# A change to a kernel

A Trainium2 kernel in raw Bass. Each change is traced through the code before it is run; then its result is given, and at the end why.

## The inputs

From the reference program:

~~~python
kernel_name = 'mk_xattn_ffn_d1_seqx_r4_8b2873'
~~~

The reference program's inputs, by name, type and shape:

~~~text
x: float32 [32, 128, 256]
ctx_768: float32 [32, 128, 192]
L0_xattn_Wq: float32 [256, 256]
L0_xattn_bq: float32 [256]
L0_xattn_Wk: float32 [192, 256]
L0_xattn_bk: float32 [256]
L0_xattn_Wv: float32 [192, 256]
L0_xattn_bv: float32 [256]
L0_xattn_Wo: float32 [256, 256]
L0_xattn_bo: float32 [256]
L0_ffn_clip_x: float32 [1]
L0_ffn_clip_down: float32 [1]
L0_ffn_w_gate: float32 [704, 256]
L0_ffn_w_up: float32 [704, 256]
L0_ffn_w_down: float32 [256, 704]
~~~

## The kernel

This version passes the check below. Parts that the changes do not touch are left out, as marked.

~~~python
import math
from contextlib import ExitStack
import concourse.bass as bass
from concourse import mybir
F32 = mybir.dt.float32
BF16 = mybir.dt.bfloat16
I16 = mybir.dt.int16
ALU = mybir.AluOpType
ACT = mybir.ActivationFunctionType
AX = mybir.AxisListType
P = 128
B, S, C = 32, 128, 256
# ... lines 13 to 16 left out
M6 = 6
LASTM = I - 5 * P
KC = C // P
# ... lines 20 to 25 left out
G = 4
GT = G * P
NG = B // G
LATE = B - 1
BEGIN, END = -6, B - 1
class Ix:
    def __init__(self, c, i=None, n=B):
# ... lines 33 to 42 left out
    def count(self, per=1, more=1):
# ... lines 44 to 55 left out
def wait(eng, sem, value):
    if not isinstance(value, int) or value > 0:
        eng.wait_ge(sem, value)
# ... lines 59 to 61 left out
def xattn_ffn(nc, x, ctxT, Wq, Wk, Wv, Wo, vectors, w_gate, w_up, w_down, consts, out):
    with ExitStack() as stack:
        def sb(name, shape, dt=F32):
            return stack.enter_context(nc.sbuf_tensor(name, shape, dt))
# ... lines 66 to 69 left out
        X = sb("X", [P, B, C])
        consts_sb = sb("consts_sb", [P, P + 4])
        ident = consts_sb[:, 0:P]
        headmask = consts_sb[:, P:P + 4]
        evenodd = sb("evenodd", [P, 2])
        own_rows = sb("own_rows", [P, 2])
        spare_row = sb("spare_row", [P, KC, 2])
        ident_bf = sb("ident_bf", [P, P], BF16)
        ones = sb("ones", [P, P])
        vectors_sb = sb("vectors_sb", [P, 2 + KC + C])
# ... lines 80 to 82 left out
        clip_exp = sb("clip_exp", [P, 2])
        sigq = sb("sigq", [P, 2])
        minus_half = sb("minus_half", [P, 1])
        Z = sb("Z", [P, B, C])
        ZMAX = sb("ZMAX", [P, B])
        down_diag = sb("down_diag", [P, KC, P])
        wdmax = sb("wdmax", [P, KC, 3])
        wgT = sb("wgT", [P, KC, M6 * P], BF16)
        wuT = sb("wuT", [P, KC, M6 * P], BF16)
        wdT = sb("wdT", [P, M6, C], BF16)
        wd5 = sb("wd5", [P, 2, C], BF16)
        wscale = sb("wscale", [P, 3, M6])
        winv = sb("winv", [P, 3, M6])
        small = sb("small", [P, 16])
        round_sb = sb("round_sb", [P, 2])
        eps_sb = sb("eps_sb", [P, 1])
# ... lines 99 to 117 stand in the diff
            "dve_hq dve_y dve_xr dve_xqT dve_res xqT_in "
            "pool_clip act_exp act_neg act_km act_xt act_v act_q act_misc act_w16 act_wT act_xr act_silu act_silu5 "
            "act_up act_h1 act_xqT "
            "pool_init pool_less1 pool_less2 pool_eps1 pool_rs1 pool_ka xh_done pool_bo pool_attn pool_eps2 pool_rs2 z_done "
            "pool_h pool_y pool_xc "
            "pe_small pe_wT pe_xqT pe_gate pe_up pe_shared pe_y").split()}
        with ExitStack() as phase_a:
            def sba(name, shape, dt=F32):
                return phase_a.enter_context(nc.sbuf_tensor(name, shape, dt))
            ctx = [sba(f"ctx{k}", [P, 2, S]) for k in range(2)]
            wq = sba("wq", [P, KC, C])
            wk = sba("wk", [P, 2, C])
            wv = sba("wv", [P, 2, C])
            wo = sba("wo", [P, KC, C])
            stats1 = sba("stats1", [P, 6])
            stats2 = sba("stats2", [P, 6])
# ... lines 134 to 155 left out
            wg_f = sba("wg_f", [P, M6, C])
            wu_f = sba("wu_f", [P, M6, C])
            wg_i = sba("wg_i", [P, M6, C], I16)
            wu_i = sba("wu_i", [P, M6, C], I16)
            wg_q = sba("wg_q", [P, M6, C], BF16)
            wu_q = sba("wu_q", [P, M6, C], BF16)
        Hb = sb("Hb", [P, NG, 5, GT])
        Hb5 = sb("Hb5", [P, NG // 2, GT])
        with ExitStack() as phase_b:
            def sbb(name, shape, dt=F32):
                return phase_b.enter_context(nc.sbuf_tensor(name, shape, dt))
            wd_f = sbb("wd_f", [P, KC, M6 * P])
            wd_i = sbb("wd_i", [P, KC, M6 * P], I16)
            wd_q = sbb("wd_q", [P, KC, M6 * P], BF16)
            xs16 = [sbb(f"xs16{k}", [P, G, C], I16) for k in range(2)]
            xs = [sbb(f"xs{k}", [P, KC, G, P], BF16) for k in range(2)]
            xqT = [sbb(f"xqT{k}", [P, KC, GT], BF16) for k in range(4)]
            upc = [sbb(f"upc{k}", [P, GT]) for k in range(3)]
        h16 = [sb(f"h16{k}", [P, 5, GT], I16) for k in range(2)]
        h165 = sb("h165", [P, GT], I16)
        hq = [sb(f"hq{k}", [P, 5, GT], BF16) for k in range(2)]
        hq5 = [sb(f"hq5{k}", [P, GT], BF16) for k in range(2)]
        y = [[sb(f"y{k}{h}", [P, 2, C]) for h in range(2)] for k in range(2)]
        TENANTS = {
            "A": [("T0", 0, "act_neg", 4, 1), ("PV", -1, "dve_o", 1, 1)],
            "B": [("T1", 0, "act_neg", 4, 2), ("K", 2, "act_km", 2, 2)],
# ... lines 182 to 184 left out
        BANK_M, BANK_XT, BANK_WO, BANK_SPARE = [ps_s[:, k, :] for k in range(4)]
# ... lines 186 to 194 left out
        def down_load(eng):
            wd = w_down.rearrange("(k p) i -> p k i", p=P)
            eng.dma_start(wd_f[:, :, 0:I], wd).then_inc(s["wd_in"], 16)
            eng.dma_start(wd_f[:, :, I:I + LASTM], wd[:, :, 5 * P:I]).then_inc(s["wd_in"], 16)
        WEIGHT_CHUNKS = [[(kind, m) for m in ms] for kind in range(3) for ms in ((0, 1, 2, 3), (4, 5))]
        def turned(n):
            bank, emptied, count = ((BANK_XT, "dve_max", B), (BANK_SPARE, "dve_max", B),
                                    (BANK_C[:, :], "dve_neg", 2), (BANK_D[:, :], "dve_neg", 2),
                                    (BANK_M, "dve_o", B - 1), (BANK_SPARE, "act_wT", 2))[n]
            return bank.bitcast(BF16), emptied, count
# ... lines 205 to 213 left out
        STRIPS = [bank[:, :] for bank in ps_g]
# ... lines 215 to 217 left out
        def up_read(i):
            g, m = divmod(i, 5)
            if m in GP[g % 2]:
                return "act_up", gp_count(g) + GP[g % 2].index(m) + 1
            return "dve_h", 5 * g - gp_count(g) + OWN[g % 2].index(m) + 1
        def multiplied(g, m):
            if m in GP[g % 2]:
                return "pool_h", gp_count(g) + GP[g % 2].index(m) + 1
            return "dve_h", 5 * g - gp_count(g) + OWN[g % 2].index(m) + 1
        def one(ap):
            return ap.rearrange("p (o t) -> p o t", o=1)
        def hidden(g, m):
            return Hb[:, g, m, :] if m < 5 else Hb5[:, g // 2, :]
        def group(ap, g):
            return ap[:, G * g:G * (g + 1), :]
# ... lines 233 to 239 left out
        def _(eng):
            def load_x(b):
                wait(eng, s[f"x{b.par}_in"], (b - 2).pair_count(16, 16))
                eng.dma_start(b.of(X), b.rows(x).rearrange("o t c -> t o c")).then_inc(s[f"x{b.par}_in"], 16)
            def load_wo():
                rows = Wo.rearrange("(c k v e d) n -> c e v d k n", c=2, k=2, v=2, e=2)
                for c in range(2):
                    for e in range(2):
                        for v in range(2):
                            at = 64 * c + 32 * e + 16 * v
                            eng.dma_start(wo[at:at + 16, :, :], rows[c, e, v]).then_inc(s["wo_in"], 16)
            def load_ctx(b):
                wait(eng, s["pe_v"], (b - 2).count())
                src = b.rows(ctxT)
                eng.dma_start(ctx[b.par][:, 0:1, :], src[:, 0:P, :].rearrange("o c t -> c o t")) \
                   .then_inc(s[f"ctx{b.par}_in"], 16)
                eng.dma_start(ctx[b.par][0:CK2, 1:2, :], src[:, P:CK, :].rearrange("o c t -> c o t")) \
                   .then_inc(s[f"ctx{b.par}_in"], 16)
            def step(b):
# ... lines 259 to 264 left out
                if b.i is None and b.c == 0:
                    gate_or_up_load(eng, w_up, wu_f, "wu_in")
# ... lines 267 to 276 left out
            gate_or_up_load(eng, w_gate, wg_f, "wg_in")
            load_x(Ix(5))
            batch_steps(step)
            for g in range(1, NG):
                eng.wait_ge(s["pool_xc"], g)
                if g > 1:
                    eng.wait_ge(s["xqT_in"], 16 * (g - 1))
                if g >= 4:
                    eng.wait_ge(s["pe_up"], 5 * (g - 3))
                    eng.wait_ge(s["pe_shared"], (g - 4) // 2 + 1)
                eng.dma_start_transpose(xqT[g % 4][:, :, :].rearrange("p k (t r) -> p (k t) r", r=P),
                                        xs[g % 2][:, :, :, :].rearrange("p k t r -> p (k t r)")) \
                   .then_inc(s["xqT_in"], 16)
            for g in range(NG):
                for half in range(2):
                    if (g, half) == (NG - 1, 1):
                        break
                    added = "dve_res" if half or g == NG - 1 else "pool_y"
# ... lines 295 to 306 stand in the diff
                for _ in range(times):
                    eng.matmul(bank[:, :], stationary, moving, start=True, stop=True)
            eng.wait_ge(s["pool_init"], 2)
            keep_busy(BANK_A, ones[:, :], vaug[0][:, :, :].rearrange("p h d -> p (h d)"), 2)
            keep_busy(BANK_A[:, 0:P], ones[:, :], ones[:, :], 1)
            eng.wait_ge(s["consts_in"], 16)
            eng.wait_ge(s["dve_init"], 2)
            def tenant(b, name, bank):
                chain = TENANTS[bank]
                at, step = [t[0] for t in chain].index(name), b
                while True:
                    at -= 1
                    if at < 0:
                        at, step = len(chain) - 1, step - 1
                        if step.i is None and step.c < BEGIN:
# ... lines 322 to 327 left out
            def project_keys(b):
# ... lines 329 to 331 left out
                tenant(b, "K", "B")
                if n.i is None and n.c == 0:
                    eng.wait_ge(s["wk_in"], 32)
# ... lines 335 to 341 left out
            def project_queries(b):
# ... lines 343 to 346 left out
                if n.i is None and n.c == 0:
                    eng.wait_ge(s["wq_in"], 16)
# ... lines 349 to 354 left out
            def project_values(b):
# ... lines 356 to 359 left out
                if n.i is None and n.c == 0:
                    eng.wait_ge(s["wv_in"], 32)
# ... lines 362 to 364 left out
            def turn_rows(b, bank=BANK_XT):
# ... lines 366 to 369 left out
                for c in range(KC):
                    mm = eng.transpose(bank[:, c * P:(c + 1) * P], xh[n.par][:, c * P:(c + 1) * P], ident[:, :])
                mm.then_inc(s["pe_xt"], 1)
            def project_out(m, bank=BANK_WO):
                if not m.there():
                    return
                if m.i is None and m.c == 0:
                    eng.wait_ge(s["wo_in"], 128)
                wait(eng, s["dve_at"], m.count())
                for k in range(KC):
                    mm = eng.matmul(bank[:, 0:C], attnT[:, k, :], wo[:, k, :],
                                    start=(k == 0), stop=(k == KC - 1))
                mm.then_inc(s["pe_wo"], 1)
            def scores(b):
# ... lines 384 to 392 left out
                for c in range(KC):
                    for w in range(4):
                        rows = slice(32 * w, 32 * w + 32)
                        mm = eng.matmul(ps_s[:, w, 2 * c * P:2 * (c + 1) * P], qT[b.par][rows, c, :],
# ... lines 397 to 407 left out
            def shifted_scores(b):
# ... lines 409 to 414 left out
                for w, bank in enumerate("ABCD"):
                    tenant(b, f"T{w}", bank)
                for c in range(KC):
                    for e in range(2):
                        for w, bank in enumerate(STRIPS):
                            rows, j = slice(32 * w, 32 * w + 32), 2 * c + e
                            mm = eng.matmul(bank[:, j * P:(j + 1) * P], ka[b.par][rows, c, e, :], qa[rows, c, e, :],
# ... lines 422 to 432 left out
            def weigh_tiles(m, tiles, bank):
                strips = bank.rearrange("p (k n v t) -> p k v n t", k=2, n=4, v=2)
# ... lines 435 to 440 left out
            def turn_weights(n):
                kind = WEIGHT_CHUNKS[n][0][0]
                eng.wait_ge(s["dve_wq"], kind + 1)
                bank, emptied, count = turned(n)
                eng.wait_ge(s[emptied], count)
                for at, (kind, m) in enumerate(WEIGHT_CHUNKS[n]):
                    for k in range(KC):
                        src = wd_q[:, k, m * P:(m + 1) * P] if kind == 2 \
                            else (wg_q, wu_q)[kind][:, m, k * P:(k + 1) * P]
                        mm = eng.transpose(bank[:, (at * KC + k) * P:(at * KC + k + 1) * P], src, ident_bf[:, :])
                mm.then_inc(s["pe_wT"], 1)
            def spread_down_scale():
                eng.wait_ge(s["dve_wscale"], 4)
                for k in range(KC):
                    mm = eng.matmul(ps_t[1][:, k * P:(k + 1) * P], ones[:, :], down_diag[:, k, :],
# ... lines 456 to 505 left out
            batch_steps(step)
            last_batches()
            def keep_busy_between(bank, w, times):
                keep_busy(bank, w[:, 1, 0:P], w[:, 0:2, 0:C], times)
            keep_busy_between(BANK_A, wg_q, 8)
            eng.wait_ge(s["act_wT"], 5)
            spread_max(eng, 1)
            keep_busy_between(BANK_A, wg_q, 6)
            def turn_x(tiles):
                bank = (ps_o if tiles[0] == 0 else BANK_C[:, :]).bitcast(BF16)
                eng.wait_ge(s["dve_xc"], 1 + tiles[0] // 2)
                for k in range(KC):
                    for t in tiles:
                        mm = eng.transpose(bank[:, k * GT + t * P:k * GT + (t + 1) * P],
                                           xs[0][:, k, t, :], ident_bf[:, :])
                mm.then_inc(s["pe_xqT"], 1)
# ... lines 522 to 534 stand in the diff
                mm.then_inc(s["pe_up"], 1)
            def shared_gate_up(g):
                wait(eng, s["act_silu5"], g // 2)
                wait(eng, s["dve_hs"], g // 2)
                cols = slice(5 * P, I)
                for even_gate in (True, False):
                    for k in range(KC):
                        for half in range(2):
                            rows = slice(LASTM * half, LASTM * half + LASTM)
                            gates = (half == 0) == even_gate
                            mm = eng.matmul(ps_t[0 if gates else 1][rows, :], (wgT if gates else wuT)[:, k, cols],
                                            xqT[(g - 1 + half) % 4][:, k, :], start=(k == 0), stop=(k == KC - 1))
                mm.then_inc(s["pe_shared"], 1)
            turn_x((0, 1))
            turn_x((2, 3))
            eng.wait_ge(s["act_wT"], 6)
            for g in range(NG):
                if g == 0:
                    eng.wait_ge(s["act_xqT"], 1)
                    eng.wait_ge(s["dve_xqT"], 1)
                else:
                    eng.wait_ge(s["xqT_in"], 16 * g)
                for m in range(5):
                    gate_up(g, m)
                    if m == 0 and g % 2:
                        shared_gate_up(g)
            eng.wait_ge(s["act_silu5"], NG // 2)
            keep_busy_between(BANK_C, wgT, 10)
            eng.wait_ge(s["dve_hs"], NG // 2)
            spread_down_scale()
            keep_busy_between(BANK_C, wgT, 5)
            spread_max(eng, 2)
            keep_busy_between(BANK_C, wgT, 6)
            eng.wait_ge(s["act_misc"], 2)
# ... lines 569 to 575 stand in the diff
                        to = bank[:, t * C:(t + 1) * C]
                        if (g, half, t) == (NG - 1, 1, 1):
                            eng.wait_ge(s["dve_y"], 2 * NG - 3)
                            to = ps_gate[0][:, 0:C]
                        for m in range(5):
                            eng.matmul(to, hq[g % 2][:, m, tok], wdT[:, m, :], start=(m == 0), stop=False)
                        mm = eng.matmul(to, hq5[g // 2 % 2][:, tok], wd5[:, g % 2, :], start=False, stop=True)
                        if t == 1 or (g, half) == (NG - 1, 1):
                            mm.then_inc(s["pe_y"], 1)
        @block.scalar
        def _(eng):
            for dst, src, landed in ((consts_sb[:, :], consts, "consts_in"),
                                     (wk[:, 0, :], Wk[0:P, :], "wk_in"),
                                     (wk[0:CK2 + 1, 1, :], Wk[P:CK + 1, :], "wk_in"),
                                     (wq[:, :, :], Wq.rearrange("(k p) n -> p k n", p=P), "wq_in"),
                                     (vectors_sb[:, :], vectors, "vectors_in")):
                eng.dma_start(dst, src).then_inc(s[landed], 16)
            eng.wait_ge(s["pool_init"], 3)
            eng.activation(small[:, 9:10], eps_sb[:, :], ACT.Exp)
            eng.dma_start(wv[:, 0, :], Wv[0:P, :]).then_inc(s["wv_in"], 16)
            eng.dma_start(wv[0:CK2 + 1, 1, :], Wv[P:CK + 1, :]).then_inc(s["wv_in"], 16)
            def negative(b, w):
                if b.there():
                    wait(eng, s["pe_st"], b.count())
                    wait(eng, s["pe_pv"], (b - 2).count())
                    eng.activation(pT[b.par][:, w, :], STRIPS[w], ACT.Relu, scale=-1.0).then_inc(s["act_neg"], 1)
            def exps(b, half):
                if b.there():
                    tiles = pT[b.par][:, 2 * half:2 * half + 2, :]
                    wait(eng, s["act_neg"], b.count(4, 2 * half + 2))
                    eng.activation(tiles, tiles, ACT.Exp, scale=-1.0).then_inc(s["act_exp"], 1)
            def halves(bank):
                return bank[:, 0:C].rearrange("p (k t) -> p k t", k=KC)
            def queries(n):
                wait(eng, s["pe_q"], n.count())
                if n.i is None and n.c == 0:
                    eng.wait_ge(s["vectors_in"], 16)
# ... lines 613 to 617 left out
            def values(b):
# ... lines 619 to 622 left out
                eng.copy(vaug[b.par][:, :, 0:D], BANK_D[:, 0:C].rearrange("p (h d) -> p h d", h=H)) \
                   .then_inc(s["act_v"], 1)
            def keys(n):
# ... lines 626 to 629 left out
                for e in range(2):
                    eng.activation(km[n.par][:, :, e, :], halves(BANK_B), ACT.Copy, scale=evenodd[:, e:e + 1]) \
                       .then_inc(s["act_km"], 1)
            def rows(n, bank=BANK_XT):
                wait(eng, s["pe_xt"], n.count())
                wait(eng, s["pe_q"], (n - 1).count())
                eng.copy(xhT[:, :, :], halves(bank)).then_inc(s["act_xt"], 1)
# ... lines 637 to 654 left out
            def scale_weights(kind, at):
                eng.wait_ge(s["dve_wscale"], kind + 1)
                src, dst = ((wg_f, wg_i), (wu_f, wu_i), (wd_f, wd_i))[kind]
                if kind == 2:
                    act = eng.activation(dst[:, at // 3, :], src[:, at // 3, :], ACT.Copy,
                                         scale=winv[:, kind, at // 3:at // 3 + 1])
                else:
                    for m in range(at, at + 3):
                        act = eng.activation(dst[:, m, :], src[:, m, :], ACT.Copy, scale=winv[:, kind, m:m + 1])
                if at == 3:
                    act.then_inc(s["act_w16"], 1)
            def copy_weights(n):
# ... lines 667 to 669 left out
                src = turned(n)[0][:, 0:chunks * C]
                if kind == 2:
                    dst, src = wdT[:, m:m + chunks, :], src.rearrange("p (m c) -> p m c", m=chunks)
                    eng.copy(dst, src).then_inc(s["act_wT"], 1)
                else:
                    dst = (wgT, wuT)[kind][:, :, m * P:(m + chunks) * P]
                    eng.copy(dst.rearrange("p k (m i) -> p k m i", m=chunks),
                             src.rearrange("p (m k i) -> p k m i", m=chunks, k=KC)).then_inc(s["act_wT"], 1)
            def steps(b):
                step(b)
                if b.i is None and b.c == 2:
                    eng.activation(clip_exp[:, :], clip_sb[:, :], ACT.Exp, scale=-1.0).then_inc(s["act_misc"], 1)
            def last_batches():
# ... lines 683 to 691 left out
                eng.activation(small[:, 8:9], round_sb[:, 0:1], ACT.Silu)
# ... lines 693 to 696 left out
                eng.copy(wd5[0:LASTM, 0, :], wdT[0:LASTM, 5, :])
                eng.copy(wd5[LASTM:, 1, :], wdT[LASTM:, 5, :]).then_inc(s["act_misc"], 1)
            batch_steps(steps)
            last_batches()
            def round_x(g):
                if g == 0:
                    eng.activation(xs16[0][:, 0:2, :], Z[:, 0:2, :], ACT.Copy, scale=small[:, 3:4]) \
                       .then_inc(s["act_xr"], 1)
                    eng.wait_ge(s["pe_xqT"], 1)
                    eng.copy(xqT[0][:, :, 0:2 * P], ps_o.bitcast(BF16).rearrange("p (k t) -> p k t", k=KC)[:, :, 0:2 * P]) \
                       .then_inc(s["act_xqT"], 1)
                elif g < NG:
                    if g == 2:
                        eng.wait_ge(s["dve_xc"], 2)
                    wait(eng, s["pool_xc"], g - 2)
                    eng.activation(xs16[g % 2][:, :, :], group(Z, g), ACT.Copy, scale=small[:, 3:4]) \
                       .then_inc(s["act_xr"], 1)
            def silu(g, m):
                i = 5 * g + m
                eng.wait_ge(s["pe_gate"], 5 * g + m + 1)
                eng.activation(hidden(g, m), ps_gate[i % 2][:, :], ACT.Silu, scale=gate_scale[:, m:m + 1]) \
                   .then_inc(s["act_silu"], 1)
                if m in GP[g % 2]:
                    nth = gp_count(g) + GP[g % 2].index(m)
# ... lines 721 to 727 stand in the diff
            eng.wait_ge(s["dve_scales"], 2)
            for g in range(NG):
                silu(g, 0)
                if g % 2:
                    round_x(g + 2)
                    eng.wait_ge(s["pe_shared"], g // 2 + 1)
                    eng.activation(hidden(g, 5), ps_t[0][:, :], ACT.Silu, scale=gate_scale[:, 5:6]) \
                       .then_inc(s["act_silu5"], 1)
                silu(g, 1)
                if g % 2 == 0:
                    round_x(g + 2)
                silu(g, 2)
                silu(g, 3)
                silu(g, 4)
# ... lines 742 to 757 stand in the diff
            fills = [(ones[:, :], 1.0), (vaug[0][:, :, :], 1.0), (eps_sb[:, :], EPS), (minus_half[:, :], -0.5),
                     (vaug[1][:, :, :], 1.0), (round_sb[:, 0:1], ROUND), (round_sb[:, 1:2], 0.0), (HMAX[:, :, :], 0.0), (wd5[:, :, :], 0.0),
                     (shifts[:, :], 0.0)]
            for dst, value in fills:
                eng.memset(dst, value).then_inc(s["pool_init"], 1)
            eng.wait_ge(s["pool_init"], NINIT)
            def spare_keys(n):
                wait(eng, s["act_km"], n.count(2, 2))
                wait(eng, s["pe_st"], (n - 2).count())
                row = spare_row[:, :, :].rearrange("p c (e o) -> p c e o", o=1).broadcast_to([P, KC, 2, S])
                eng.tensor_tensor(ka[n.par][:, :, :, :], km[n.par][:, :, :, :], row, ALU.add).then_inc(s["pool_ka"], 1)
            def clip(b):
                if b.there():
                    tiles = pT[b.par][:, 0:2, :]
                    wait(eng, s["act_exp"], b.count(2, 1))
                    eng.tensor_scalar(tiles, tiles, 2.0, FLOOR, ALU.min, ALU.max).then_inc(s["pool_clip"], 1)
            def step(b):
                n, m = b + 3, b - 4
                if b.c < B:
                    clip(b - 1)
                own_n = n.there() and (n.i is not None or n.c > 0)
                own_m = m.there() and (m.i is not None or m.c < B - 2)
                if n.there():
                    wait(eng, s["dve_mv1"], n.count())
                    eng.tensor_tensor(vareps1[:, :], mv1[n.par][:, 1:2], eps_sb[:, :], ALU.add) \
# ... lines 783 to 787 left out
                if m.there():
                    wait(eng, s["dve_mv2"], m.count())
                    eng.tensor_tensor(vareps2[:, :], mv2[m.par][:, 1:2], eps_sb[:, :], ALU.add) \
# ... lines 791 to 796 left out
                if divided.there() and (b.i is not None or b.c < B + 1):
                    wait(eng, s["dve_rc"], divided.count())
                    wait(eng, s["dve_at"], (divided - 1).count())
                    inv = rc[:, :].rearrange("p (h o) -> p h o", o=1).broadcast_to([P, H, D])
                    eng.tensor_tensor(attn[:, :, :], o32[:, :, 0:D], inv, ALU.mult).then_inc(s["pool_attn"], 1)
# ... lines 802 to 811 left out
                if own_n:
# ... lines 813 to 815 left out
                    eng.tensor_scalar(xh[n.par][:, :], X[:, n.c, :], less1[:, 0:1], rstd1[:, 0:1],
                                      ALU.add, ALU.mult).then_inc(s["xh_done"], 1)
                if own_m:
                    wait(eng, s["pool_rs2"], m.count())
                    wait(eng, s["pool_less2"], m.count())
                    eng.tensor_scalar(Z[:, m.c, :], X[:, m.c, :], less2[:, 0:1], rstd2[:, 0:1],
                                      ALU.add, ALU.mult).then_inc(s["z_done"], 1)
                if n.there():
                    if n.i is None and n.c == 0:
                        eng.wait_ge(s["vectors_in"], 16)
                        eng.wait_ge(s["xh_done"], 1)
                    eng.tensor_tensor(n.of(X), n.of(X), bo_sb[:, :, :], ALU.add).then_inc(s["pool_bo"], 1)
# ... lines 828 to 832 left out
            for b in range(LATE, B + 2):
                step(Ix(b))
            for m, vareps, rstd in ((B - 2, vareps2, rstd2), (B - 1, vareps1, rstd1)):
                eng.wait_ge(s["dve_mv2"], m + 1)
                eng.tensor_tensor(vareps[:, :], mv2[m % 2][:, 1:2], eps_sb[:, :], ALU.add).then_inc(s["pool_eps2"], 1)
                eng.wait_ge(s["pool_eps2"], m + 1)
                if m == B - 2:
                    eng.wait_ge(s["z_done"], m)
                eng.tensor_tensor(rstd[:, :], vareps[:, :], minus_half[:, :], ALU.pow).then_inc(s["pool_rs2"], 1)
            def clip_x(g):
                if g < NG:
# ... lines 844 to 852 left out
            for g in range(NG):
                if g % 2:
                    clip_x(g + 2)
                for nth, m in enumerate(GP[g % 2], gp_count(g)):
                    eng.wait_ge(s["act_silu"], 5 * g + m + 1)
                    eng.wait_ge(s["act_up"], nth + 1)
                    eng.tensor_tensor(hidden(g, m), hidden(g, m), upc[nth % 3][:, :], ALU.mult).then_inc(s["pool_h"], 1)
                    if m == 1 and g % 2 == 0:
                        clip_x(g + 2)
            for g in range(NG - 1):
                eng.wait_ge(s["dve_y"], 2 * g + 1)
                yb = y[g % 2][0][:, :, :]
                eng.tensor_tensor(yb, yb, X[:, G * g:G * g + 2, :], ALU.add).then_inc(s["pool_y"], 1)
        @block.vector
        def _(eng):
            for k in range(2):
                eng.memset(ctx[k][CK2:CK2 + 1, 1, :], 1.0).then_inc(s["dve_init"], 1)
            def row_max(b):
                if b.there():
                    wait(eng, s["pe_s"], b.count())
                    eng.tensor_reduce(mx[:, :, :], ps_s[:, :, :].rearrange("p w (j t) -> p w j t", j=4),
                                      AX.X, ALU.max).then_inc(s["dve_max"], 1)
            def clamp_max(b):
                if b.there():
# ... lines 877 to 880 left out
                    to = shifts[:, 16:].rearrange("p (e w r) -> p w r e", e=2, w=4)[:, :, 0:KC, :]
                    eng.tensor_scalar(to, mx[:, :, :].rearrange("p w (c e) -> p w c e", c=KC), CLAMP, LOW - CLAMP,
                                      ALU.min, ALU.max).then_inc(s["dve_m"], 1)
            def shifted_rows(b):
                if b.there():
# ... lines 886 to 890 left out
                    for e in range(2):
                        shift = BANK_M[:, e * P:(e + 1) * P].rearrange("p (o t) -> p o t", o=1).broadcast_to([P, KC, P])
                        rows = eng.scalar_tensor_tensor(out=qa[:, :, e, :], in0=qT[b.par][:, :, :],
                                                        scalar=own_rows[:, e:e + 1], in1=shift,
                                                        op0=ALU.mult, op1=ALU.add)
# ... lines 896 to 911 left out
            small_step = chained("dve_small")
            def weight_max(kind, m):
                if m == 0:
                    landed, count = (("wg_in", 48), ("wu_in", 48), ("wd_in", 32))[kind]
                    eng.wait_ge(s[landed], count)
                if kind == 2:
                    to, w = wdmax[:, m // 3, m % 3:m % 3 + 1], wd_f[:, m // 3, m % 3 * C:(m % 3 + 1) * C]
                else:
                    to, w = wscale[:, kind, m:m + 1], (wg_f, wu_f)[kind][:, m, :]
                largest_of_rows = eng.tensor_reduce(to, w, AX.X, ALU.max, apply_absolute_value=True)
# ... lines 922 to 926 left out
                rows = KC if kind == 2 else M6
                sc, inv = wscale[:, kind, 0:rows], winv[:, kind, 0:rows]
                if kind == 2:
                    weight_step(eng.tensor_reduce(sc, wdmax[:, :, :], AX.X, ALU.max))
                weight_step(eng.tensor_scalar(sc, sc, 1.0 / QMAX, None, ALU.mult))
                eng.reciprocal(inv, sc).then_inc(s["dve_wscale"], 1)
                if kind == 2:
                    for k in range(KC):
                        diag = eng.tensor_scalar(down_diag[:, k, :], ident[:, :], wscale[:, 2, k:k + 1],
                                                 None, ALU.mult)
                    diag.then_inc(s["dve_wscale"], 1)
            def turn_heads(m, bank=BANK_A[:, :]):
# ... lines 939 to 942 left out
                eng.transpose(o32[:, :, :].rearrange("p h r -> p (h r)"), bank).then_inc(s["dve_o"], 1)
                wait(eng, s["dve_o"], m.count())
                eng.reciprocal(rc[:, :], o32[:, :, D]).then_inc(s["dve_rc"], 1)
# ... lines 946 to 952 left out
            def normalise(to, rows, mv, rstd, finished):
                eng.tensor_scalar(to, rows, mv[:, 0:1], rstd[:, 0:1], ALU.subtract, ALU.mult) \
                   .then_inc(s[finished], 1)
            def step(b):
# ... lines 957 to 962 left out
                if (n - 1).there():
                    eng.bn_aggr(mv1[(n - 1).par][:, :], stats1[:, :]).then_inc(s["dve_mv1"], 1)
                    if n.i is None and n.c == 1:
                        eng.wait_ge(s["consts_in"], 16)
                        eng.tensor_tensor(evenodd[:, :], headmask[:, 0:2], headmask[:, 2:4], ALU.add) \
                           .then_inc(s["dve_init"], 1)
                        for e in range(2):
                            row = 16 * (1 - e)
                            spare = ident[:, :].rearrange("p (w r) -> p r w", w=4)[:, row:row + KC, :]
                            eng.tensor_reduce(spare_row[:, :, e], spare, AX.X, ALU.add).then_inc(s["dve_init"], 1)
                        eng.wait_ge(s["dve_init"], 5)
                        eng.tensor_scalar(own_rows[:, :], evenodd[:, :], D ** 0.5, None, ALU.mult)
                        eng.tensor_scalar(spare_row[:, :, :], spare_row[:, :, :], -1.0, None, ALU.mult) \
                           .then_inc(s["dve_init"], 1)
                        eng.wait_ge(s["pool_rs1"], 1)
                        normalise(xh[0][:, :], X[:, 0, :], mv1[0], rstd1, "xh_done")
# ... lines 979 to 989 left out
                if m.there():
                    wait(eng, s["pe_wo"], m.count())
                    wait(eng, s["pool_bo"], m.count())
                    xb = m.of(X)
                    eng.tensor_tensor(xb, BANK_WO[:, 0:C].rearrange("p (o c) -> p o c", o=1), xb, ALU.add) \
# ... lines 995 to 1000 left out
                if (b - 5).there():
                    wait(eng, s["z_done"], (b - 5).count())
                    eng.tensor_reduce((b - 5).of(ZMAX), (b - 5).of(Z), AX.X, ALU.max,
                                      apply_absolute_value=True).then_inc(s["dve_zmax"], 1)
                if m.there():
                    eng.bn_stats(stats2[:, :].rearrange("p (o c) -> p o c", o=1), m.of(X)).then_inc(s["dve_st2"], 1)
                if n.there():
                    eng.bn_stats(stats1[:, :].rearrange("p (o c) -> p o c", o=1), n.of(X)).then_inc(s["dve_st1"], 1)
            def whole_weights(n):
                eng.wait_ge(s["act_w16"], n + 1)
                src, dst = ((wg_i, wg_q), (wu_i, wu_q), (wd_i, wd_q))[n]
                eng.tensor_copy(dst[:, :, :], src[:, :, :]).then_inc(s["dve_wq"], 1)
            def steps(b):
# ... lines 1014 to 1019 left out
                if b.i is None and b.c == 3:
                    eng.tensor_copy(ident_bf[:, :], ident[:, :]).then_inc(s["dve_init"], 1)
                    eng.wait_ge(s["act_misc"], 1)
                    small_step(eng.tensor_scalar(clip_exp[:, :], clip_exp[:, :], 1.0, None, ALU.add))
                    small_step(eng.reciprocal(sigq[:, :], clip_exp[:, :]))
                    small_step(eng.tensor_scalar(sigq[:, :], sigq[:, :], 1.0 / QMAX, None, ALU.mult))
            def residual(m, bank):
                wait(eng, s["pe_wo"], m.count())
                wait(eng, s["pool_bo"], m.count())
                xb = m.of(X)
                eng.tensor_tensor(xb, bank[:, 0:C].rearrange("p (o c) -> p o c", o=1), xb, ALU.add) \
                   .then_inc(s["dve_x1"], 1)
            def statistics(m):
                eng.wait_ge(s["dve_x1"], m.count())
                eng.wait_ge(s["dve_mv2"], (m - 1).count())
                eng.bn_stats(stats2[:, :].rearrange("p (o c) -> p o c", o=1), m.of(X)).then_inc(s["dve_st2"], 1)
            def moments(m):
                eng.wait_ge(s["dve_st2"], m.count())
                eng.wait_ge(s["z_done"], min(m.c - 1, B - 2))
                eng.wait_ge(s["pool_eps2"], m.c - 1)
                eng.bn_aggr(mv2[m.par][:, :], stats2[:, :]).then_inc(s["dve_mv2"], 1)
            def largest_z(m, n=1):
                eng.tensor_reduce(ZMAX[:, m.c:m.c + n], Z[:, m.c:m.c + n, :], AX.X, ALU.max,
                                  apply_absolute_value=True).then_inc(s["dve_zmax"], 1)
            def last_batches():
# ... lines 1045 to 1064 left out
                for half in range(2):
                    heads, cols = slice(8 * half, 8 * half + 8), slice(C * half, C * half + C)
                    k = slice(half, half + 1)
# ... lines 1068 to 1071 left out
                    eng.reciprocal(late_rc[:, heads], late_o[:, heads, D]).then_inc(s["dve_rc"], 1)
                    eng.wait_ge(s["dve_rc"], b.count(1, 1 + half))
                    inv = late_rc[:, heads].rearrange("p (h o) -> p h o", o=1).broadcast_to([P, 8, D])
                    eng.tensor_tensor(late_attn[:, heads, :], late_o[:, heads, 0:D], inv, ALU.mult) \
# ... lines 1076 to 1090 left out
                for m, rstd in ((b - 1, rstd2), (b, rstd1)):
                    eng.wait_ge(s["pool_rs2"], m.count())
                    normalise(Z[:, m.c, :], X[:, m.c, :], mv2[m.par], rstd, "z_done")
                eng.wait_ge(s["z_done"], B)
# ... lines 1095 to 1097 left out
            eng.wait_ge(s["dve_zmax"], B - 3)
            small_step(eng.tensor_reduce(small[:, 0:1], ZMAX[:, :], AX.X, ALU.max))
            eng.tensor_scalar(spread_diag[:, :], ident[:, :], small[:, 0:1], None, ALU.mult).then_inc(s["dve_part"], 1)
            eng.wait_ge(s["pe_small"], 1)
            small_step(eng.tensor_reduce(small[:, 1:2], ps_o[:, 256:256 + P], AX.X, ALU.max))
            small_step(eng.tensor_scalar(small[:, 2:3], small[:, 1:2], sigq[:, 0:1], None, ALU.mult))
            eng.reciprocal(small[:, 3:4], small[:, 2:3]).then_inc(s["dve_scales"], 1)
            def clip_first_x():
                eng.wait_ge(s["dve_scales"], 1)
                eng.tensor_scalar(xs16[0][:, 2:4, :], Z[:, 2:4, :], small[:, 3:4], None, ALU.mult) \
                   .then_inc(s["dve_xr"], 1)
                for half in range(2):
                    bs = slice(2 * half, 2 * half + 2)
# ... lines 1111 to 1117 left out
                eng.tensor_copy(xqT[0][:, :, 2 * P:], turned_x[:, :, 2 * P:]).then_inc(s["dve_xqT"], 1)
            def largest(g, m, n=1):
                if g < 0:
                    return
                if m < 5:
                    for chunk in range(m, m + n):
                        done, count = multiplied(g, chunk)
                        eng.wait_ge(s[done], count)
                    to = HMAX[:, m:m + n, g]
                else:
                    eng.wait_ge(s["dve_hs"], g // 2 + 1)
                    to = HMAX[:, 5, g:g + 1]
                eng.tensor_reduce(to, Hb[:, g, m:m + n, :] if n > 1 else hidden(g, m), AX.X, ALU.max,
                                  apply_absolute_value=True) \
                   .then_inc(s["dve_hmax"], 1)
            def product(g, m):
# ... lines 1134 to 1150 stand in the diff
                shared_product(g)
                product(g, 2)
                largest(g, 0, 3)
                if g % 2:
                    largest(g, 5)
                product(g, 4)
            g = NG - 1
            product(g, 0)
            largest(g - 1, 3, 2)
            shared_product(g)
            product(g, 2)
            product(g, 4)
            largest(g, 0, 3)
# ... lines 1164 to 1178 stand in the diff
                eng.tensor_scalar(hq[g % 2][:, :, tok], h16[g % 2][:, :, tok], QMAX, -QMAX - 1, ALU.min, ALU.max) \
# ... lines 1180 to 1225 stand in the diff
                eng.tensor_tensor(yb, yb, X[:, B - 2 + t, :], ALU.add).then_inc(s["dve_res"], 1)
def kernel(x, ctx_768, L0_xattn_Wq, L0_xattn_bq, L0_xattn_Wk, L0_xattn_bk, L0_xattn_Wv, L0_xattn_bv,
           L0_xattn_Wo, L0_xattn_bo, L0_ffn_clip_x, L0_ffn_clip_down, L0_ffn_w_gate, L0_ffn_w_up,
           L0_ffn_w_down):
    import numpy as np
    import concourse.bacc as bacc
    from concourse.bass_utils import run_bass_kernel_spmd
    consts = np.zeros((P, P + 4), np.float32)
    consts[:, :P] = np.eye(P)
    for p in range(P):
        consts[p, P + p // D % 4] = D ** -0.5
    def padded(*rows):
        stacked = np.concatenate(rows)
        return np.concatenate([stacked, np.zeros((2 * P - len(stacked), C), stacked.dtype)])
    arrays = {
        "x": np.asarray(x),
# ... lines 1242 to 1246 left out
        "vectors": np.concatenate([
            np.broadcast_to(np.concatenate([np.asarray(L0_ffn_clip_x), np.asarray(L0_ffn_clip_down)]), (P, 2)),
            np.asarray(L0_xattn_bq).reshape(KC, P).T,
            np.broadcast_to(np.asarray(L0_xattn_bo), (P, C))], 1),
# ... lines 1251 to 1257 left out
    aps.append(nc.dram_tensor("out", (B, S, C), F32, kind="ExternalOutput").ap())
# ... lines 1259 to 1261 left out
~~~

## The check

Each version is built for the chip and then run in the instruction-level simulator with its race detector on. The run must end, and the outputs must be finite and agree with the reference within bounds. A version can fail by a data race, a semaphore race, a deadlock, NaN or inf, wrong values, a read of memory that it has not written, or a refusal by the build. The simulator fills memory that was never written with NaN and refuses most reads of bytes that still belong to an earlier tile. The race detector takes semaphore waits and drains, with what follows from them, as order. Queue order serves between TensorE's matmuls and transposes, except in the row-tile case below; on another engine it does not order a compute instruction's write after an earlier compute instruction's read, whatever the distance. It also counts as data races, when nothing orders them, two engines on one PSUM bank and 32-partition quadrant, reads included; two matmuls from different row tiles of one tiling mode into one bank and quadrant; and two Pool instructions in which different Q7 cores both read or both write the same 16 partitions, the cores being counted from each operand's start partition. A wait on an engine's compute instruction covers its earlier compute instructions. Most reads of SBUF or PSUM bytes last written under another tensor's name are refused, padding included.

## Change 1, to the kernel above

~~~diff
--- before.py
+++ after.py
@@ -99,19 +99,17 @@
         wdrow = sb("wdrow", [P, C])
         gate_scale = sb("gate_scale", [P, M6])
         up_scale = sb("up_scale", [P, M6])
-        hs = sb("hs", [P, M6])
         HMAX = sb("HMAX", [P, M6, NG])
-        HMAXS = sb("HMAXS", [P, M6, NG])
         spread_diag = sb("spread_diag", [P, P])
         ps_s = pb("ps_s", [P, 4, 512])
         ps_g = [pb(f"ps_g{k}", [P, 512]) for k in range(4)]
         BANK_A, BANK_B, BANK_C, BANK_D = ps_g
         ps_o = ps_s[:, 0, :]
-        ps_up = (ps_s[:, 1, :], ps_s[:, 2, :], ps_s[:, 3, :])
+        ps_up = (ps_s[:, 1, :], ps_s[:, 2, :], ps_s[:, 3, :], ps_s[:, 0, :])
         ps_gate = (BANK_A, BANK_B)
         ps_t = (BANK_C, BANK_D)
         s = {n: sem(n) for n in (
-            "consts_in vectors_in wk_in wq_in wv_in wo_in ctx0_in ctx1_in x0_in x1_in wg_in wu_in wd_in out0_done out1_done "
+            "consts_in vectors_in wk_in wq_in wv_in wo_in ctx0_in ctx1_in x0_in x1_in wg_in wu_in wd_in out00_done out01_done out10_done out11_done "
             "pe_s pe_m pe_st pe_pv pe_k pe_xt pe_v pe_q pe_wo "
             "dve_init dve_max dve_m dve_qa dve_clip dve_o dve_rc dve_at dve_divided dve_x1 dve_st1 dve_st2 dve_mv1 dve_mv2 "
             "dve_zmax dve_small dve_w dve_neg dve_wmax dve_wscale dve_wq dve_part dve_scales dve_xc dve_h dve_hs dve_hmax dve_h16 "
@@ -295,12 +293,13 @@
                     eng.wait_ge(s[added], NG if g == NG - 1 else g + 1)
                     at = G * g + 2 * half
                     eng.dma_start(out[at:at + 2].rearrange("o t c -> t o c"),
-                                  y[g % 2][half][:, :, :]).then_inc(s[f"out{g % 2}_done"], 16)
+                                  y[g % 2][half][:, :, :]).then_inc(s[f"out{g % 2}{half}_done"], 16)
             for t in range(2):
                 eng.wait_ge(s["dve_res"], NG + 1 + t)
-                eng.dma_start(out[B - 2 + t], y[(NG - 1) % 2][1][:, t, :]).then_inc(s[f"out{(NG - 1) % 2}_done"], 16)
+                eng.dma_start(out[B - 2 + t], y[(NG - 1) % 2][1][:, t, :]).then_inc(s["out11_done"], 16)
             for par in range(2):
-                eng.wait_ge(s[f"out{par}_done"], 32 * (NG // 2) + 16 * par)
+                eng.wait_ge(s[f"out{par}0_done"], 16 * (NG // 2))
+                eng.wait_ge(s[f"out{par}1_done"], 16 * (NG // 2 + par))
         @block.tensor
         def _(eng):
             def keep_busy(bank, stationary, moving, times):
@@ -522,13 +521,13 @@
             def gate_up(g, m):
                 i = 5 * g + m
                 cols = slice(m * P, m * P + P)
-                gate, up = ps_gate[i % 2][:, :], ps_up[i % 3]
+                gate, up = ps_gate[i % 2][:, :], ps_up[i % 4]
                 wait(eng, s["act_silu"], i - 1)
                 for k in range(KC):
                     mm = eng.matmul(gate, wgT[:, k, cols], xqT[g % 4][:, k, :], start=(k == 0), stop=(k == KC - 1))
                 mm.then_inc(s["pe_gate"], 1)
-                if i >= 3:
-                    read, count = up_read(i - 3)
+                if i >= 4:
+                    read, count = up_read(i - 4)
                     eng.wait_ge(s[read], count)
                 for k in range(KC):
                     mm = eng.matmul(up, wuT[:, k, cols], xqT[g % 4][:, k, :], start=(k == 0), stop=(k == KC - 1))
@@ -569,7 +568,10 @@
             for g in range(NG):
                 for half in range(2):
                     eng.wait_ge(s["dve_hq"], half + 1 if g == 0 else g + 2)
-                    wait(eng, s["dve_y"], 2 * (g - 2) + half + 1)
+                    if half:
+                        wait(eng, s["dve_res"], g - 1)
+                    else:
+                        wait(eng, s["dve_y"], 2 * (g - 2) + 1)
                     bank = ps_up[1 + half] if g % 2 else ps_gate[half]
                     for t in range(2):
                         tok = slice((2 * half + t) * P, (2 * half + t + 1) * P)
@@ -721,7 +723,8 @@
                     k = nth % 3
                     eng.wait_ge(s["pe_up"], 5 * g + m + 1)
                     wait(eng, s["pool_h"], nth - 2)
-                    eng.copy(upc[k][:, :], ps_up[i % 3]).then_inc(s["act_up"], 1)
+                    eng.activation(upc[k][:, :], ps_up[i % 4], ACT.Copy, scale=up_scale[:, m:m + 1]) \
+                       .then_inc(s["act_up"], 1)
             eng.wait_ge(s["dve_scales"], 1)
             round_x(0)
             round_x(1)
@@ -742,16 +745,15 @@
             eng.wait_ge(s["dve_scales"], 3)
             for half in range(2):
                 tok = slice(half * GT // 2, (half + 1) * GT // 2)
-                for m in range(3):
-                    act = eng.activation(h16[0][:, m, tok], Hb[:, 0, m, tok], ACT.Copy, scale=hs[:, m:m + 1])
-                act.then_inc(s["act_h1"], 1)
+                eng.activation(h16[0][:, 0:3, tok], Hb[:, 0, 0:3, tok], ACT.Copy, scale=small[:, 5:6]) \
+                   .then_inc(s["act_h1"], 1)
             for g in range(1, NG):
                 wait(eng, s["dve_hq"], g if g > 1 else 0)
-                for m in range(3 if g == 1 else 5):
-                    act = eng.activation(h16[g % 2][:, m, :], Hb[:, g, m, :], ACT.Copy, scale=hs[:, m:m + 1])
+                own = slice(0, 4 if g == 1 else 5)
+                act = eng.activation(h16[g % 2][:, own, :], Hb[:, g, own, :], ACT.Copy, scale=small[:, 5:6])
                 if g % 2 == 0:
                     eng.wait_ge(s["dve_hq"], g + 1)
-                    act = eng.activation(h165[:, :], hidden(g, 5), ACT.Copy, scale=hs[:, 5:6])
+                    act = eng.activation(h165[:, :], hidden(g, 5), ACT.Copy, scale=small[:, 5:6])
                 act.then_inc(s["act_h1"], 1)
         @block.gpsimd
         def _(eng):
@@ -1134,17 +1136,18 @@
                 i = 5 * g + m
                 eng.wait_ge(s["act_silu"], i + 1)
                 eng.wait_ge(s["pe_up"], 5 * g + m + 1)
-                eng.tensor_tensor(hidden(g, m), ps_up[i % 3], hidden(g, m), ALU.mult).then_inc(s["dve_h"], 1)
+                eng.scalar_tensor_tensor(hidden(g, m), ps_up[i % 4], up_scale[:, m:m + 1], hidden(g, m),
+                                         ALU.mult, ALU.mult).then_inc(s["dve_h"], 1)
             def shared_product(g):
                 if g % 2:
                     eng.wait_ge(s["act_silu5"], g // 2 + 1)
                     eng.wait_ge(s["pe_shared"], g // 2 + 1)
-                    eng.tensor_tensor(hidden(g, 5), ps_t[1][:, :], hidden(g, 5), ALU.mult).then_inc(s["dve_hs"], 1)
+                    eng.scalar_tensor_tensor(hidden(g, 5), ps_t[1][:, :], up_scale[:, 5:6], hidden(g, 5),
+                                             ALU.mult, ALU.mult).then_inc(s["dve_hs"], 1)
             clip_first_x()
             copy_xT()
             eng.tensor_scalar(gate_scale[:, :], wscale[:, 0, :], small[:, 2:3], None, ALU.mult) \
                .then_inc(s["dve_scales"], 1)
-            small_step(eng.tensor_scalar(up_scale[:, :], wscale[:, 1, :], small[:, 2:3], None, ALU.mult))
             for g in range(NG - 1):
                 product(g, 0)
                 largest(g - 1, 3, 2)
@@ -1164,15 +1167,12 @@
             largest(g, 5)
             largest(g, 3, 2)
             eng.wait_ge(s["dve_hmax"], 2 * NG + NG // 2)
-            wide = up_scale[:, :].rearrange("p (m o) -> p m o", o=1).broadcast_to([P, M6, NG])
-            small_step(eng.tensor_tensor(HMAXS[:, :, :], HMAX[:, :, :], wide, ALU.mult))
-            small_step(eng.tensor_reduce(small[:, 0:1], HMAXS[:, :, :].rearrange("p m g -> p (m g)"), AX.X, ALU.max))
+            small_step(eng.tensor_reduce(small[:, 0:1], HMAX[:, :, :].rearrange("p m g -> p (m g)"), AX.X, ALU.max))
             eng.tensor_scalar(spread_diag[:, :], ident[:, :], small[:, 0:1], None, ALU.mult).then_inc(s["dve_part"], 1)
             eng.wait_ge(s["pe_small"], 3)
             small_step(eng.tensor_reduce(small[:, 1:2], ps_o[:, 256:256 + P], AX.X, ALU.max))
             small_step(eng.tensor_scalar(small[:, 4:5], small[:, 1:2], sigq[:, 1:2], None, ALU.mult))
-            small_step(eng.reciprocal(small[:, 5:6], small[:, 4:5]))
-            eng.tensor_scalar(hs[:, :], up_scale[:, :], small[:, 5:6], None, ALU.mult).then_inc(s["dve_scales"], 1)
+            eng.reciprocal(small[:, 5:6], small[:, 4:5]).then_inc(s["dve_scales"], 1)
             def clip_h(g, tok):
                 if g % 2 == 0:
                     eng.tensor_scalar(hq5[g // 2 % 2][:, tok], h165[:, tok], QMAX, -QMAX - 1, ALU.min, ALU.max)
@@ -1180,46 +1180,47 @@
                    .then_inc(s["dve_hq"], 1)
             def first_group(half):
                 tok = slice(half * GT // 2, (half + 1) * GT // 2)
-                for m in (3, 4, 5):
-                    to = h16[0][:, m, tok] if m < 5 else h165[:, tok]
-                    eng.tensor_scalar(to, hidden(0, m)[:, tok], hs[:, m:m + 1], None, ALU.mult) \
-                       .then_inc(s["dve_h16"], 1)
+                for to, src in ((h16[0][:, 3:5, tok], Hb[:, 0, 3:5, tok]), (h165[:, tok], hidden(0, 5)[:, tok])):
+                    eng.tensor_scalar(to, src, small[:, 5:6], None, ALU.mult).then_inc(s["dve_h16"], 1)
                 eng.wait_ge(s["act_h1"], half + 1)
-                eng.wait_ge(s["dve_h16"], 3 * half + 3)
+                eng.wait_ge(s["dve_h16"], 2 * half + 2)
                 clip_h(0, tok)
             def scale_y(g, half):
                 row = one(wdrow[:, :]).broadcast_to([P, 2, C])
                 bank = ps_up[1 + half] if g % 2 else ps_gate[half][:, :]
                 eng.wait_ge(s["pe_y"], 2 * g + half + 1)
-                wait(eng, s[f"out{g % 2}_done"], 32 * (g // 2))
-                eng.tensor_tensor(y[g % 2][half][:, :, :], bank.rearrange("p (b c) -> p b c", b=2), row, ALU.mult) \
-                   .then_inc(s["dve_y"], 1)
+                if half == 0:
+                    wait(eng, s[f"out{g % 2}0_done"], 16 * (g // 2))
+                raw = bank.rearrange("p (b c) -> p b c", b=2)
+                scaled = raw if half else y[g % 2][0][:, :, :]
+                eng.tensor_tensor(scaled, raw, row, ALU.mult).then_inc(s["dve_y"], 1)
             eng.wait_ge(s["dve_scales"], 3)
             for half in range(2):
                 first_group(half)
-            for m in (3, 4):
-                eng.tensor_scalar(h16[1][:, m, :], hidden(1, m), hs[:, m:m + 1], None, ALU.mult).then_inc(s["dve_h16"], 1)
+            eng.tensor_scalar(h16[1][:, 4, :], hidden(1, 4), small[:, 5:6], None, ALU.mult).then_inc(s["dve_h16"], 1)
+            small_step(eng.tensor_scalar(wdrow[:, :], ps_t[1][:, 0:C], small[:, 4:5], None, ALU.mult))
             for g in range(NG):
                 if g + 1 < NG:
                     eng.wait_ge(s["act_h1"], g + 3)
                     wait(eng, s["pe_y"], 2 * g)
                     if g == 0:
-                        eng.wait_ge(s["dve_h16"], 8)
+                        eng.wait_ge(s["dve_h16"], 5)
                     clip_h(g + 1, slice(0, GT))
-                if g == 0:
-                    small_step(eng.tensor_scalar(wdrow[:, :], ps_t[1][:, 0:C], small[:, 4:5], None, ALU.mult))
                 scale_y(g, 0)
                 if g < NG - 1:
                     scale_y(g, 1)
                     eng.wait_ge(s["dve_y"], 2 * g + 2)
-                    yb = y[g % 2][1][:, :, :]
-                    eng.tensor_tensor(yb, yb, X[:, G * g + 2:G * g + 4, :], ALU.add).then_inc(s["dve_res"], 1)
+                    wait(eng, s[f"out{g % 2}1_done"], 16 * (g // 2))
+                    scaled = (ps_up[2] if g % 2 else ps_gate[1][:, :]).rearrange("p (b c) -> p b c", b=2)
+                    eng.tensor_tensor(y[g % 2][1][:, :, :], scaled, X[:, G * g + 2:G * g + 4, :], ALU.add) \
+                       .then_inc(s["dve_res"], 1)
             eng.wait_ge(s["dve_y"], 2 * NG - 1)
             yb = y[(NG - 1) % 2][0][:, :, :]
             eng.tensor_tensor(yb, yb, X[:, B - 4:B - 2, :], ALU.add).then_inc(s["dve_res"], 1)
             for t in range(2):
                 g = NG - 1
                 eng.wait_ge(s["pe_y"], 2 * NG + t)
+                wait(eng, s["out11_done"], 16 * (NG // 2 - 1))
                 yb = y[g % 2][1][:, t, :]
                 eng.tensor_tensor(yb, (ps_up[2], ps_gate[0])[t][:, 0:C], wdrow[:, :], ALU.mult).then_inc(s["dve_y"], 1)
                 eng.wait_ge(s["dve_y"], 2 * NG + t)
~~~

### Trace

1. Inventory of the diff, in order.
 - Allocations: `hs` and `HMAXS` go. `ps_up` gains a fourth bank, `ps_s[:, 0, :]`. `out0_done`/`out1_done` become four semaphores.
 - Sync: output DMAs signal `out{par}{half}_done`, and the closing waits change.
 - PE `gate_up`: `i % 4`, with the reader wait at `i - 4`.
 - PE down projection: half 1 waits on `dve_res`.
 - ACT `silu`: the up copy becomes an activation with `scale=up_scale[:, m:m + 1]`.
 - ACT rounding of h: merged over m, scale `small[:, 5:6]`; group 1 takes m 0 to 3.
 - DVE `product`/`shared_product`: `scalar_tensor_tensor` with `up_scale`. The `small_step(...)` that computes `up_scale` is removed.
 - DVE maximum: taken from `HMAX` directly; `hs` is gone.
 - DVE end: `first_group` merged, `wdrow` computed earlier, half 1 scaled in place in PSUM, out waits moved.

2. Fourth up bank. `ps_s[:, 0, :]` is also `ps_o` and `BANK_M`. Trip i=3 (g=0, m=3) writes it. Could the turned x tiles still be there? `turn_x((0, 1))` writes `ps_o` and ACT copies it out with `act_xqT`. PE runs `eng.wait_ge(s["act_xqT"], 1)` before g=0, which closes this.
 The DVE read of `ps_o[:, 256:256 + P]` precedes the `dve_xc` increments that `turn_x` waits for, by DVE's semaphore steps.

3. Reuse of up banks. At i=4, bank 0 of the tuple was read by product i=0, and PE waits on `up_read(0)`. At i=20 the wait is `up_read(16)`; at i=39, `up_read(35)`. Each names the previous tenant of the same slot, since 4 divides the difference. After the loop `spread_max(eng, 2)` targets `ps_o`, whose last up tenant is i=39. Its body is left out, but `dve_part` is incremented only after the `dve_hmax` total, which follows that reader. No conflict is shown.

4. Output semaphores. `out00`, `out01` and `out10` each get 4 DMAs, so 64; the waits ask 64. `out11` gets g=1, 3, 5 (48) plus two single-row DMAs, 80; the wait asks 16*(4+1)=80. The counts agree.

5. `y` buffers. Half 0 at g=2 waits `out00_done` at 16, the DMA of g=0. Half 1 at g=3 waits `out11_done` at 16, the DMA of g=1. The final rows wait 48, which is g=1, 3, 5. At t=1 the same 48 is asked while the t=0 DMA may be adding; but 48 had already been observed at t=0 on that engine, so later increments cannot stand in for a missing one. Closed by `wait(eng, s["out11_done"], 16 * (NG // 2 - 1))`.

6. In-place PSUM scaling. Half 1 writes `raw` over itself, increments `dve_y`, then the residual waits `dve_y` at 2g+2 and reads `scaled`. One PSUM input each, an fp32 write: the Trainium skill's PSUM page allows both.
 Could PE overwrite early? At g=2 half 1 PE waits `dve_res` 1, the residual of g=0. At g=7 it waits 6, the residual of g=5, the last user of `ps_up[2]`. For the last t, `ps_gate[0]` needs `dve_y` 13, which is `scale_y(6, 0)`. All match. No cycle appears: DVE trip g−2 does not need PE's y of group g.

7. Rounding counts. `first_group` now gives 2 `dve_h16` per half: waits 2 and 4 match. The group-1 instruction makes 5, and the wait is 5. `act_h1` is 2 plus one per later group; `g + 3` is 3 at g=0. ACT covers m 0..3 of group 1 and DVE m=4, so every chunk is written once.

8. `wdrow` now precedes the loop. `small_step` follows it as before and `small[:, 4:5]` was produced through chained steps. `ps_t[1]` is filled by `spread_down_scale`, whose matmuls come before `spread_max(eng, 2)` in PE order, and `dve_scales` 3 comes after `pe_small` 3. Ordered.

9. The scale operand. Question: who writes `up_scale` before its first read? The new readers are `scalar_tensor_tensor(hidden(g, m), ps_up[i % 4], up_scale[:, m:m + 1], ...)`, the shared product with `up_scale[:, 5:6]`, and ACT's `scale=up_scale[:, m:m + 1]`.
 The only printed writer in the old kernel was `small_step(eng.tensor_scalar(up_scale[:, :], wscale[:, 1, :], small[:, 2:3], None, ALU.mult))`, and the diff deletes it. No added line writes `up_scale`. The neighbouring `gate_scale` instruction writes only `gate_scale`.

10. Could another hunk or an unseen line supply it? The hunk offsets are continuous: −2 after the first, −1 after sync, +2 after the PE hunks, +3 then +2 after ACT, and 1134→1136, +3 at 1164→1167. There is no hidden change. An untouched earlier line would have to form the product from `small[:, 2:3]`, which is computed only shortly before `clip_first_x()`; the old code formed the complete `up_scale` after that, so a second writer has no purpose. The tensor is declared by `up_scale = sb("up_scale", [P, M6])` in the outer stack, ahead of the phases, so no phase tensor lends it bytes.

11. Consequence. The first trip is `product(0, 0)`: after `act_silu` 1 and `pe_up` 1 DVE reads `up_scale[:, 0:1]`, never written. ACT's copy for a Pool chunk reads it likewise. The bytes hold NaN, and the multiplication would carry NaN into `Hb` and `HMAX`. This does not depend on any schedule, since there is no writer to race with.

12. Weighing. The bank, semaphore and buffer changes close by count. The removed initialisation of `up_scale` is met at the first product on every schedule. The forecast is a failure by a read of never-written memory; if the read itself is not reported, the same fault would show as NaN.

Verdict before the run: it reads memory that it has not written, or goes out of bounds (chance of passing: 3 in 100).

### Result

The version read memory that it had not written, or went out of bounds.

~~~text
RuntimeError: Attempt to read data for sbuf tensor up_scale (id: 32) accessed memory that's uninitialized
~~~

## Trying a fix

Step 9 found this fault: the message's `up_scale` (id 32) is the tensor whose only printed writer the change deleted. The repair must supply it to DVE and ACT; placed ahead of `gate_scale`, it is covered by ACT's existing wait for `dve_scales` 2.

~~~diff
--- before.py
+++ after.py
@@ -1147,4 +1147,5 @@
             clip_first_x()
             copy_xT()
+            small_step(eng.tensor_scalar(up_scale[:, :], wscale[:, 1, :], small[:, 2:3], None, ALU.mult))
             eng.tensor_scalar(gate_scale[:, :], wscale[:, 0, :], small[:, 2:3], None, ALU.mult) \
                .then_inc(s["dve_scales"], 1)
~~~

`small_step` likely waits for its own instruction, so the DVE products read finished scales. The second increment of `dve_scales` now follows the write, which orders ACT's first read after it. No count or allocation changes. The remaining risk is a later fault that the first one hid, in the in-place PSUM scaling or the split output semaphores; their printed counts agree, so a pass is likely. Chance of passing: 90 in 100.

The patched version passed the check.

The run confirms that the product, put back ahead of `gate_scale`, ends the refused read and that the version stays within the check; the patched version was not run on a chip. It cures the fault. It keeps the whole change except the deletion of this line. The line could also stand right after `small[:, 2:3]` is computed (not run). What `small_step` waits for is left out, as the forecast's "likely" marks. The printed code orders the DVE products without it: each waits for `act_silu` or `act_silu5`, which ACT raises only after its wait for `dve_scales` 2.

## Why change 1 failed

The deciding rule, a read of unwritten memory, comes from the check; the missing writer comes from the code. Before the change the product stood ahead of its printed readers, all on the Vector engine, so it could follow the `gate_scale` instruction. With ACT as a new reader, that old place would leave the write outside what ACT's wait for `dve_scales` 2 covers (not run). A chip would meet the fault too: it would multiply by whatever bytes were left there (not run).

The trace in hindsight. Step 9 decided it, and its search for a writer holds. Step 10 rested partly on left-out lines, inferring that a second writer "has no purpose"; the message settles that doubt. The NaN spread in step 11 was not run, since the simulator refused the read first. The patched version keeps the fourth up bank, the in-place PSUM scaling and the split semaphores of steps 2 to 8, so those doubts close for the check, though no run tested any of them alone. The trace named no second fault.

To carry over. When a change deletes an instruction or moves a tensor's reads earlier, search for the line that still writes the tensor before its first read. If a second engine now reads it, check that this engine waits, directly or through other waits, for that write.
